# A change to a kernel

A Trainium2 kernel in raw Bass. Each change is traced through the code before it is run; then its result is given, and at the end why.

## The inputs

From the reference program:

~~~python
kernel_name = 'mk_flamingo_gated_d4_seqx_r4_ca3a4e'
~~~

The reference program's inputs, by name, type and shape:

~~~text
x: float32 [2, 1024, 256]
ctx_512: float32 [2, 64, 128]
g_xattn: float32 [4]
g_ffn: float32 [4]
L0_xattn_Wq: float32 [256, 1024]
L0_xattn_Wk: float32 [128, 1024]
L0_xattn_Wv: float32 [128, 1024]
L0_xattn_Wo: float32 [1024, 256]
L0_xattn_bo: float32 [256]
L0_ffn_Wr: float32 [256, 8]
L0_ffn_W1: float32 [8, 256, 1024]
L0_ffn_W2: float32 [8, 1024, 256]
L1_xattn_Wq: float32 [256, 256]
L1_xattn_bq: float32 [256]
L1_xattn_Wk: float32 [128, 256]
L1_xattn_bk: float32 [256]
L1_xattn_Wv: float32 [128, 256]
L1_xattn_bv: float32 [256]
L1_ffn_base_W: float32 [256, 256]
L1_ffn_base_b: float32 [256]
L1_ffn_disc_mu: float32 [8, 256]
L1_ffn_disc_sigma: float32 [8, 256]
L1_ffn_down_W: float32 [8, 256, 64]
L1_ffn_down_b: float32 [8, 64]
L1_ffn_up_W: float32 [8, 64, 256]
L1_ffn_up_b: float32 [8, 256]
L1_ffn_conv_W: float32 [8, 256, 256]
L1_ffn_conv_b: float32 [8, 256]
L2_xattn_Wq: float32 [256, 256]
L2_xattn_Wkv: float32 [512, 128]
L2_xattn_Wo: float32 [256, 256]
L2_ffn_U1: float32 [256, 64]
L2_ffn_V1: float32 [64, 1024]
L2_ffn_b1: float32 [1024]
L2_ffn_U2: float32 [1024, 64]
L2_ffn_V2: float32 [64, 256]
L2_ffn_b2: float32 [256]
L3_xattn_ln1_g: float32 [256]
L3_xattn_ln1_b: float32 [256]
L3_xattn_ln2_g: float32 [256]
L3_xattn_ln2_b: float32 [256]
L3_xattn_a1_wq: float32 [16, 256, 32]
L3_xattn_a1_wk: float32 [16, 256, 32]
L3_xattn_a1_wv: float32 [16, 256, 32]
L3_xattn_a1_li1_w: float32 [512, 256]
L3_xattn_a1_li1_b: float32 [256]
L3_xattn_a1_lnx_g: float32 [256]
L3_xattn_a1_lnx_b: float32 [256]
L3_xattn_a1_lny_g: float32 [256]
L3_xattn_a1_lny_b: float32 [256]
L3_xattn_a1_ln3_g: float32 [256]
L3_xattn_a1_ln3_b: float32 [256]
L3_xattn_a1_li2_w: float32 [256, 1024]
L3_xattn_a1_li2_b: float32 [1024]
L3_xattn_a1_li3_w: float32 [1024, 256]
L3_xattn_a1_li3_b: float32 [256]
L3_xattn_a2_wq: float32 [16, 256, 32]
L3_xattn_a2_wk: float32 [16, 128, 32]
L3_xattn_a2_wv: float32 [16, 128, 32]
L3_xattn_a2_li1_w: float32 [512, 256]
L3_xattn_a2_li1_b: float32 [256]
L3_xattn_a2_lnx_g: float32 [256]
L3_xattn_a2_lnx_b: float32 [256]
L3_xattn_a2_lny_g: float32 [128]
L3_xattn_a2_lny_b: float32 [128]
L3_xattn_a2_ln3_g: float32 [256]
L3_xattn_a2_ln3_b: float32 [256]
L3_xattn_a2_li2_w: float32 [256, 1024]
L3_xattn_a2_li2_b: float32 [1024]
L3_xattn_a2_li3_w: float32 [1024, 256]
L3_xattn_a2_li3_b: float32 [256]
L3_ffn_ln_gamma: float32 [256]
L3_ffn_ln_beta: float32 [256]
L3_ffn_router_w: float32 [256, 8]
L3_ffn_gate_up_w: float32 [8, 256, 2048]
L3_ffn_down_w: float32 [8, 1024, 256]
L3_ffn_shared_gate_up_w: float32 [256, 512]
L3_ffn_shared_down_w: float32 [256, 256]
~~~

## The kernel

This version passes the check below. Parts that the changes do not touch are left out, as marked.

~~~python
from contextlib import ExitStack
import concourse.bass as bass
from concourse import mybir
F32 = mybir.dt.float32
I32 = mybir.dt.int32
BF16 = mybir.dt.bfloat16
ALU = mybir.AluOpType
ACT = mybir.ActivationFunctionType
AX_X = mybir.AxisListType.X
P = 128
D = 256
DC = D // P
B = 2
T = 2048
TILES = T // P
PAIRS = TILES // 2
TOK = T // B
KEYS = 64
KD = 128
# ... lines 20 to 22 left out
PAIR = 2 * P
# ... lines 24 to 28 left out
def named_semaphores(nc, stage):
    taken = []
    def sem(name):
        taken.append(nc.alloc_semaphore(f"{stage}_{name}"))
        return taken[-1]
    def clear_semaphores():
        nc.clear_and_free_semaphores(taken)
        nc.all_engine_barrier()
    return sem, clear_semaphores
def make_core(nc, ctx):
    def sb(name, shape, dtype=F32):
        return ctx.enter_context(nc.sbuf_tensor(name, shape, dtype))
# ... lines 41 to 43 left out
        "xt": sb("x_features", [P, DC, T]),
        "xn": sb("xn_tokens", [P, TILES, D]),
        "ident": sb("ident", [P, P]),
        "gate_attn": sb("gate_attn", [P, 4]),
        "gate_ffn": sb("gate_ffn", [P, 4]),
        "ctx_t": sb("ctx_t", [P, B * KEYS]),
        "ctx_norm_t": sb("ctx_norm_t", [P, B * KEYS]),
        "areas": [sb(f"weights{n}", [P, words]) for n, words in enumerate(AREA_WORDS)],
        "ps": ctx.enter_context(nc.psum_tensor("banks", [P, 8, 512], F32)),
# ... lines 53 to 60 left out
        part = core["areas"][area][0:shape[0], used:used + size]
# ... lines 62 to 68 left out
    loads, needed = make(carve)
    return loads, core["nc"].alloc_semaphore(f"{name}_weights_in"), 16 * len(loads), needed
def fetch(sp, plan):
    loads, weights_in, _, _ = plan
    for dst, src in loads:
        sp.dma_start(dst, src).then_inc(weights_in, 16)
def tiles_of(tensor):
    return lambda i: tensor[:, i, :]
def pair_of(tensor, j):
    return tensor[:, 2 * j:2 * j + 2, :].rearrange("p u d -> p (u d)")
# ... lines 79 to 95 left out
def layer_norm(core, ctx, sem, name, twice=False):
    nc, ps = core["nc"], core["ps"]
    def sb(part, shape):
        return ctx.enter_context(nc.sbuf_tensor(f"{name}_{part}", shape, F32))
# ... lines 100 to 134 left out
    def turn(pe, j, src, bank=7):
        pe.wait_ge(normalised, j + 1)
        if j >= 1:
            pe.wait_ge(stored, j)
        for c in range(DC):
            for u in range(2):
                last = nc.tensor.transpose(ps[:, bank, c * PAIR + u * P:c * PAIR + (u + 1) * P],
                                           src(2 * j + u)[:, c * P:(c + 1) * P], core["ident"][:, :])
        last.then_inc(turned, 1)
    def store(act, j, dsts, bank=7):
        act.wait_ge(turned, j + 1)
        for dst, gamma, beta in dsts:
# ... lines 147 to 157 left out
    nc, ps = core["nc"], core["ps"]
    def sb(name, shape):
        return ctx.enter_context(nc.sbuf_tensor(f"open_{name}", shape, F32))
# ... lines 161 to 191 left out
    def gpsimd(pool):
        nc.gpsimd.memset(core["ident"][:, :], 0.0).then_inc(ident_zero, 1)
        pool.wait_ge(ident_zero, 1)
        nc.gpsimd.affine_select(out=core["ident"][:, :], in_=core["ident"][:, :], compare_op=ALU.not_equal,
                                fill=1.0, base=0, pattern=[[-1, P]], channel_multiplier=1).then_inc(ident_made, 1)
# ... lines 197 to 215 left out
            nc.vector.tensor_scalar(core["xn"][:, i, :], core["x"][:, i, :], mv[:, i, 0:1], rs[:, i:i + 1],
                                    ALU.subtract, ALU.mult).then_inc(x_normalised, 1)
# ... lines 218 to 221 left out
        nc.tensor.transpose(ps[:, 0, 0:P], c_in[:, :], core["ident"][:, :]).then_inc(ctx_turned, 1)
        pe.wait_ge(ctx_normalised, 1)
        nc.tensor.transpose(ps[:, 1, 0:P], c_norm[:, :], core["ident"][:, :]).then_inc(ctx_turned, 1)
# ... lines 225 to 238 left out
    nc, ps = core["nc"], core["ps"]
# ... lines 240 to 249 left out
        def sb(part, shape):
            return ctx.enter_context(nc.sbuf_tensor(f"{name}_{part}", shape, F32))
        _, weights_in, weights_total, (finish, bias_row, gb) = plan
        wq_t, wo, turns, wk, wv = finish(sb)
        sem, clear_semaphores = named_semaphores(nc, name)
        w_turned, w_stored = sem("w_turned"), sem("w_stored")
        mask_set, mask_made = sem("mask_set"), sem("mask_made")
# ... lines 257 to 259 left out
        scores_ready, centred, exped = sem("scores_ready"), sem("centred"), sem("exped")
        probs_ready, probs_turned, probs_stored = sem("probs_ready"), sem("probs_turned"), sem("probs_stored")
        out_ready, out_added = sem("out_ready"), sem("out_added")
        if narrow:
            ctx_twice_made, values_ready, values_made = sem("ctx_twice_made"), sem("values_ready"), sem("values_made")
            heads_ready, heads_stored = sem("heads_ready"), sem("heads_stored")
        (norm_measure, norm_root, norm_normalise, norm_turn, norm_store,
         norm_stored) = layer_norm(core, ctx, sem, name + "_norm")
        mask = sb("mask", [P, per])
# ... lines 269 to 272 left out
            ctx_twice = sb("ctx_twice", [P, B, 2, KEYS])
            half = sb("half", [P, 2])
            v_blk = sb("v_blk", [P, B, HEADS, width])
            heads = sb("heads", [P, 2, chunks, P])
        else:
            fold_v = sb("fold_v", [P, B, HK // P, D])
        ex = sb("ex", [P, 3, HEADS, KEYS])
        mx = sb("mx", [P, 2, HEADS])
        sm = sb("sm", [P, 2, HEADS])
        pt = sb("pt", [P, 2, HK])
# ... lines 283 to 294 left out
        before = opening(core, a, ctx, sem) if opens else {}
        with nc.Block() as block:
            @block.sync
            def _(sp):
                if opens:
                    before["sync"](sp)
                    fetch(sp, plan)
                fetch(sp, following)
# ... lines 303 to 342 left out
                        last = nc.tensor.transpose(ps[:, n % 2, q * P:(q + 1) * P], src, core["ident"][:, :])
# ... lines 344 to 376 left out
                                last = nc.tensor.matmul(ps[:, 2 * (i % 2) + h, :], core["xt"][:, dc, i * P:(i + 1) * P],
                                                        fold_q[:, b, dc, h * 512:(h + 1) * 512],
                                                        start=(dc == 0), stop=(dc == DC - 1))
# ... lines 380 to 427 left out
                        norm_turn(pe, (i - TURN) // 2, tiles_of(core["xn"]))
# ... lines 429 to 519 left out
                        norm_normalise(dve, (i - OUT - 2) // 2, out_tile, tiles_of(core["xn"]))
# ... lines 521 to 535 left out
def attention_weights(a, layout, bias, norm_out):
    def make(carve):
        loads, finish = layout(carve)
        bias_row, gb = carve([P, D]), carve([P, 2, DC])
        if bias:
            loads = loads + [(bias_row[:, :], rows(a[bias]))]
        if norm_out:
            loads = loads + [(gb[:, k, :], columns(a[n])) for k, n in enumerate(norm_out)]
        return loads, (finish, bias_row, gb)
    return make
def layout_l0(a):
    def layout(carve):
        wq, wk, wv, wo = carve([P, DC, 1024]), carve([P, 1024]), carve([P, 1024]), carve([P, 8, D])
        loads = [(wq[:, :, :], a["L0_xattn_Wq"].rearrange("(c p) n -> p c n", p=P)),
                 (wk[:, :], a["L0_xattn_Wk"]), (wv[:, :], a["L0_xattn_Wv"]),
                 (wo[:, :, :], a["L0_xattn_Wo"].rearrange("(c p) n -> p c n", p=P))]
        def finish(sb):
            wq_t = sb("wq_t", [P, 8, D])
            turns = [([wq[:, dc, c * P:(c + 1) * P] for c in (2 * q, 2 * q + 1) for dc in range(DC)],
                      wq_t[:, 2 * q:2 * q + 2, :].rearrange("p c d -> p (c d)")) for q in range(4)]
            return wq_t, wo, turns, wk, wv
        return loads, finish
    return layout
def copy_bank(nc, dst, bank_ap):
    return nc.scalar.activation(dst, bank_ap, ACT.Copy)
# ... lines 561 to 563 left out
        loads = [(wr[:, :, :], a[router].rearrange("(c p) e -> p c e", p=P))]
# ... lines 565 to 574 left out
    nc, ps = core["nc"], core["ps"]
# ... lines 576 to 579 left out
    gate = core["gate_ffn"][:, 0:1]
# ... lines 581 to 587 left out
        def sb(part, shape, dtype=F32):
            return ctx.enter_context(nc.sbuf_tensor(f"{name}_{part}", shape, dtype))
        sem, clear_semaphores = named_semaphores(nc, name)
        made, xn_sent, x_sent, shares_made = sem("made"), sem("xn_sent"), sem("x_sent"), sem("shares_made")
        raw_ready, raw_stored = sem("raw_ready"), sem("raw_stored")
        logits_ready, shifted, exped = sem("logits_ready"), sem("shifted"), sem("exped")
# ... lines 594 to 599 left out
        out_ready, y_stored, added = sem("out_ready"), sem("y_stored"), sem("added")
# ... lines 601 to 618 left out
        _, weights_in, weights_total, (wr, _, _, _) = plan
# ... lines 620 to 628 left out
                    sp.dma_start(in_tiles(xn_rows)[:, at, 0:D], core["xn"][:, at, :]).then_inc(xn_sent, 16)
# ... lines 630 to 685 left out
                        last = nc.tensor.matmul(ps[0:E, g, :], wr[:, dc, :], core["xt"][:, dc, g * 512:(g + 1) * 512],
                                                start=(dc == 0), stop=(dc == DC - 1))
# ... lines 688 to 709 left out
                def turn(t):
                    pe.wait_ge(rows_in[t], 32)
                    if t >= 1:
                        pe.wait_ge(rows_stored, t)
                    for c in range(DC):
                        for u in range(2):
                            last = nc.tensor.transpose(ps[:, 7, c * PAIR + u * P:c * PAIR + (u + 1) * P],
                                                       xr[:, t, u, c * P:(c + 1) * P], core["ident"][:, :])
                    last.then_inc(rows_turned, 1)
# ... lines 719 to 751 left out
                    norm_turn(pe, j, tiles_of(core["xn"]))
# ... lines 753 to 859 left out
    nc, ps = core["nc"], core["ps"]
    name, full, half = "l3f", TOP2_FULL, TOP2_HALF
# ... lines 862 to 867 left out
    gate = core["gate_ffn"][:, 3:4]
# ... lines 869 to 881 left out
        def sb(part, shape, dtype=F32):
            return ctx.enter_context(nc.sbuf_tensor(f"{name}_{part}", shape, dtype))
        sem, clear_semaphores = named_semaphores(nc, name)
        made, xn_sent, shares_made = sem("made"), sem("xn_sent"), sem("shares_made")
        raw_ready, raw_stored = sem("raw_ready"), sem("raw_stored")
        logits_ready, shifted, exped = sem("logits_ready"), sem("shifted"), sem("exped")
# ... lines 888 to 896 left out
        out_ready, weighed, y_stored, added = sem("out_ready"), sem("weighed"), sem("y_stored"), sem("added")
# ... lines 898 to 1076 left out
                def turn(t):
                    pe.wait_ge(rows_in[t % 2], rows_in_through(t))
                    if t >= 1:
                        pe.wait_ge(rows_stored, t)
                    for c in range(DC):
                        for u in range(units(t)):
                            last = nc.tensor.transpose(ps[:, 7, c * PAIR + u * P:c * PAIR + (u + 1) * P],
                                                       xr[:, t % 2, u, c * P:(c + 1) * P], core["ident"][:, :])
                    last.then_inc(rows_turned, 1)
# ... lines 1086 to 1368 left out
    def make(carve):
        wq, wq_t = carve([P, DC, D]), carve([P, DC, D])
        wk, wv = carve([P, D]), carve([P, D])
        bq, bk, bv = carve([P, DC]), carve([P, DC]), carve([P, D])
        loads = [(wq[:, :, :], a["L1_xattn_Wq"].rearrange("(c p) n -> p c n", p=P)), (wk[:, :], a["L1_xattn_Wk"]),
                 (wv[:, :], a["L1_xattn_Wv"]), (bq[:, :], columns(a["L1_xattn_bq"])),
                 (bk[:, :], columns(a["L1_xattn_bk"])), (bv[:, :], rows(a["L1_xattn_bv"]))]
        return loads, (wq, wq_t, wk, wv, bq, bk, bv)
    return make
def stage_one_head(core, a, plan, following):
    nc, ps = core["nc"], core["ps"]
    gate = core["gate_attn"][:, 1:2]
    BK = B * KEYS
    with ExitStack() as ctx:
        _, weights_in, weights_total, (wq, wq_t, wk, wv, bq, bk, bv) = plan
        def sb(part, shape):
            return ctx.enter_context(nc.sbuf_tensor(f"l1a_{part}", shape, F32))
# ... lines 1386 to 1403 left out
        with nc.Block() as block:
            @block.sync
            def _(sp):
                fetch(sp, following)
            @block.gpsimd
            def _(pool):
                nc.gpsimd.memset(ex[:, :, :, :, :], 0.0).then_inc(zeroed, 1)
                for j in range(PAIRS):
                    norm_root(pool, j)
# ... lines 1413 to 1494 left out
            def _(dve):
# ... lines 1496 to 1498 left out
                nc.vector.tensor_tensor(values[:, :], ps[:, 2, 0:D], bv[:, :], ALU.add).then_inc(values_made, 1)
                dve.wait_ge(fold_stored, 2)
                dve.wait_ge(zeroed, 1)
                for j in range(PAIRS + 4):
                    if 3 <= j <= PAIRS + 2:
                        norm_normalise(dve, j - 3, tiles_of(core["x"]), tiles_of(core["xn"]))
                    if 1 <= j <= PAIRS:
                        k = j - 1
                        dve.wait_ge(exped, k + 1)
# ... lines 1508 to 1513 left out
                    if j < PAIRS:
                        b = j // (PAIRS // B)
                        dve.wait_ge(scores_ready, j + 1)
                        if j >= 2:
                            dve.wait_ge(probs_turned, j - 1)
# ... lines 1519 to 1524 left out
                        nc.vector.tensor_tensor(own(j), own(j), mx[:, j % 2, :].unsqueeze(2).to_broadcast([P, 2, KEYS]),
                                                ALU.subtract).then_inc(centred, 1)
                    if 2 <= j <= PAIRS + 1:
                        k = j - 2
                        dve.wait_ge(out_ready, k + 1)
                        x2 = pair_of(core["x"], k)
                        nc.vector.scalar_tensor_tensor(x2, ps[:, 5 + k % 2, :], gate, x2, ALU.mult,
                                                       ALU.add).then_inc(out_added, 1)
                        dve.drain()
                        norm_measure(dve, k, tiles_of(core["x"]))
        clear_semaphores()
def adapter_weights(a):
    R = 64
    def make(carve):
        base = carve([P, DC, D])
        base_row = carve([P, D])
        mu, sigma = carve([E, D]), carve([E, D])
        down_b, up_b, conv_b = carve([E, R]), carve([E, D]), carve([E, D])
        loads = [(base[:, :, :], a["L1_ffn_base_W"].rearrange("(c p) d -> p c d", p=P)),
                 (base_row[:, :], rows(a["L1_ffn_base_b"])), (mu[:, :], a["L1_ffn_disc_mu"]),
                 (sigma[:, :], a["L1_ffn_disc_sigma"]), (down_b[:, :], a["L1_ffn_down_b"]),
# ... lines 1546 to 1552 stand in the diff
    with ExitStack() as ctx:
        _, weights_in, weights_total, (base, base_row, mu, sigma, down_b, up_b, conv_b) = plan
        def sb(part, shape, dtype=F32):
            return ctx.enter_context(nc.sbuf_tensor(f"l1f_{part}", shape, dtype))
        sem, clear_semaphores = named_semaphores(nc, "l1f")
        made = sem("made")
# ... lines 1559 to 1563 left out
        hid_ready, hid_stored, out_ready, out_added = sem("hid_ready"), sem("hid_stored"), sem("out_ready"), sem("out_added")
        (norm_measure, norm_root, norm_normalise, norm_turn, norm_store,
         norm_stored) = layer_norm(core, ctx, sem, "l1f_norm")
# ... lines 1567 to 1617 left out
        with nc.Block() as block:
            @block.sync
            def _(sp):
                fetch(sp, following)
            @block.gpsimd
            def _(pool):
                nc.gpsimd.memset(down[:, :, :, :], 0.0).then_inc(made, 1)
                nc.gpsimd.memset(up_t[:, :, :, :], 0.0).then_inc(made, 1)
                nc.gpsimd.memset(wide[:, 2], 1.0).then_inc(made, 1)
                nc.gpsimd.memset(down_col[:, :], 0.0).then_inc(made, 1)
                nc.gpsimd.iota(iota_e[:, :], [[1, E]], base=0, channel_multiplier=0,
# ... lines 1629 to 1634 stand in the diff
                    pool.indirect_dma_start(dst, None, src, bass.IndirectOffsetOnAxis(ap=index, axis=0),
                                            bounds_check=bound - 1, oob_is_err=False).then_inc(gathered, 16)
# ... lines 1637 to 1654 left out
            def _(pe):
# ... lines 1656 to 1669 left out
                for b in range(B):
                    last = nc.tensor.transpose(ps[0:E, 2, b * P:(b + 1) * P], hot[:, b, :], core["ident"][:, :])
                last.then_inc(hot_turned, 1)
# ... lines 1673 to 1678 stand in the diff
                    if n >= 7 + DC + 1:
                        pe.wait_ge(step_stored, n if n == 7 + DC + 1 else n - 1)
                    for go in emit:
# ... lines 1682 to 1687 stand in the diff
                        if j >= 2:
                            pe.wait_ge(hid_stored, j - 1)
                        for dc in range(DC):
                            last = nc.tensor.matmul(ps[:, 2 + j % 2, 0:PAIR], down[:, b, dc, :],
                                                    core["xt"][:, dc, PAIR * j:PAIR * (j + 1)],
                                                    start=(dc == 0), stop=(dc == DC - 1))
                        last.then_inc(hid_ready, 1)
                    if 1 <= j <= PAIRS:
                        k = j - 1
                        pe.wait_ge(hid_stored, k + 1)
                        if k >= 2:
                            pe.wait_ge(out_added, k - 1)
# ... lines 1700 to 1707 left out
                        last.then_inc(out_ready, 1)
# ... lines 1709 to 1711 left out
            def _(act):
                for dc in range(DC):
                    for b in range(B):
                        last = nc.scalar.activation(junk[:, :], core["xt"][:, dc, b * TOK:(b + 1) * TOK], ACT.Square,
                                                    accum_out=sums[:, 1, dc, b:b + 1])
                        act.drain()
                nc.scalar.activation(junk[:, 0:1], core["xt"][:, 0, 0:1], ACT.Copy).then_inc(squares_made, 1)
                act.wait_ge(inv_turned, 1)
                copy_bank(nc, inv_t[:, :, :, :].rearrange("p k c e -> p (k c e)"), ps[:, 2, 0:3 * DC * E]).then_inc(means_wide, 1)
                act.wait_ge(hot_turned, 1)
# ... lines 1722 to 1727 stand in the diff
                            down_col[0:R, :], ps[0:R, n % 2, 0:B * P].rearrange("p (b n) -> p b n", b=B)[:, :, 0], ACT.Copy)
                    else:
                        last = copy_bank(nc, dst, ps[0:rows_n, n % 2, 0:cols])
                    last.then_inc(step_stored, 1)
                for j in range(PAIRS + 3):
                    if j < PAIRS:
                        act.wait_ge(hid_ready, j + 1)
                        if j >= 2:
                            act.wait_ge(out_ready, j - 1)
# ... lines 1737 to 1741 left out
            def _(dve):
                tt, ts = nc.vector.tensor_tensor, nc.vector.tensor_scalar
                dve.wait_ge(weights_in, weights_total)
# ... lines 1745 to 1757 left out
                dve.wait_ge(made, 6)
# ... lines 1759 to 1773 left out
                tt(hot[:, :, :], cand[:, :, :], low[:, :].unsqueeze(2).to_broadcast([P, B, E]),
# ... lines 1775 to 1777 left out
                for k, (size, first_row) in enumerate(((D, 0), (D, P), (R, 0))):
                    ts(where_f[:, k, :], index[:, :], float(size), float(first_row), ALU.mult, ALU.add)
                dve.drain()
                ts(where_f[:, :, :].rearrange("p k b -> p (k b)"), where_f[:, :, :].rearrange("p k b -> p (k b)"),
# ... lines 1782 to 1787 stand in the diff
                ts(const[:, :, :], const[:, :, :], gate, None, ALU.mult).then_inc(const_made, 1)
                for j in range(PAIRS + 3):
                    if 2 <= j <= PAIRS + 1:
                        k = j - 2
                        dve.wait_ge(out_ready, k + 1)
                        dve.wait_ge(bias_added, k + 1)
                        x2 = pair_of(core["x"], k)
                        nc.vector.scalar_tensor_tensor(x2, ps[:, 4 + k % 2, :], gate, x2, ALU.mult,
                                                       ALU.add).then_inc(out_added, 1)
                        dve.drain()
                        norm_measure(dve, k, tiles_of(core["x"]))
# ... lines 1799 to 1818 stand in the diff
        u1, v1 = carve([P, DC, R]), carve([P, FC // 2, P])
        u2, v2 = carve([P, FC, R]), carve([P, D])
        b1, b2 = carve([P, FC]), carve([P, D])
        loads = [(u1[:, :, :], a["L2_ffn_U1"].rearrange("(c p) r -> p c r", p=P)),
# ... lines 1823 to 1825 left out
        loads += [(v1[s * R:(s + 1) * R, :, :], v1_sides[s]) for s in range(2)]
# ... lines 1827 to 1829 left out
def stage_low_rank(core, a, plan, following):
    nc, ps = core["nc"], core["ps"]
    gate = core["gate_ffn"][:, 2:3]
    R = 64
    with ExitStack() as ctx:
        _, weights_in, weights_total, (u1, v1, u2, v2, b1, b2) = plan
        def sb(part, shape):
            return ctx.enter_context(nc.sbuf_tensor(f"l2f_{part}", shape, F32))
        sem, clear_semaphores = named_semaphores(nc, "l2f")
        bias_made, bias_added = sem("bias_made"), sem("bias_added")
        p_ready, p_stored, hid_ready, hid_stored = sem("p_ready"), sem("p_stored"), sem("hid_ready"), sem("hid_stored")
        q_ready, q_stored, out_ready, out_added = sem("q_ready"), sem("q_stored"), sem("out_ready"), sem("out_added")
        (norm_measure, norm_root, norm_normalise, norm_turn, norm_store,
         norm_stored) = layer_norm(core, ctx, sem, "l2f_norm", twice=True)
# ... lines 1844 to 1846 left out
        with nc.Block() as block:
            @block.sync
            def _(sp):
                fetch(sp, following)
            @block.gpsimd
            def _(pool):
                pool.wait_ge(bias_made, 1)
                for j in range(PAIRS):
                    for u in range(2):
                        i = 2 * j + u
                        last = nc.gpsimd.tensor_tensor(core["x"][:, i, :], core["x"][:, i, :], b2[:, :], ALU.add)
                    last.then_inc(bias_added, 1)
                for j in range(PAIRS):
                    norm_root(pool, j)
            @block.tensor
            def _(pe):
                pe.wait_ge(weights_in, weights_total)
# ... lines 1864 to 1890 left out
                def output(k):
                    pe.wait_ge(q_stored, k + 1)
                    if k >= 1:
                        pe.wait_ge(out_added, k)
                    for u in range(2):
                        last = nc.tensor.matmul(ps[:, 5, u * D:(u + 1) * D], qr[:, k % 2, u * P:(u + 1) * P], v2[:, :],
                                                start=True, stop=True)
                    last.then_inc(out_ready, 1)
# ... lines 1899 to 1935 left out
            def _(dve):
                dve.wait_ge(weights_in, weights_total)
                nc.vector.tensor_scalar(b2[:, :], b2[:, :], gate, None, ALU.mult).then_inc(bias_made, 1)
                for j in range(PAIRS):
                    dve.wait_ge(out_ready, j + 1)
                    dve.wait_ge(bias_added, j + 1)
                    x2 = pair_of(core["x"], j)
# ... lines 1943 to 1949 left out
GROUPS = L3_HEADS // GROUP
ENTRIES = B * GROUPS
KC = TOK // P
def self_attention_scratch(nc):
# ... lines 1954 to 1956 left out
    values = dram("l3_values", [ENTRIES, P, KC, P], F32)
    heads_out = dram("l3_heads_out", [ENTRIES, P, TOK], F32)
    return parts, values, heads_out
def self_project_weights(a):
    HD = L3_HEADS * L3_WIDTH
    def make(carve):
        wq, wk, wv = carve([P, DC, HD]), carve([P, DC, HD]), carve([P, DC, HD])
        ln1 = carve([P, 2, D])
        gb = carve([P, 4, DC])
        loads = [(ln1[:, 0, :], rows(a["L3_xattn_ln1_g"])), (ln1[:, 1, :], rows(a["L3_xattn_ln1_b"]))]
        loads += [(gb[:, k, :], columns(a["L3_xattn_a1_" + n])) for k, n in enumerate(("lnx_g", "lnx_b", "lny_g", "lny_b"))]
        loads += [(w[:, c, :].rearrange("p (h d) -> p h d", h=L3_HEADS),
                   a["L3_xattn_a1_" + n].rearrange("h (c p) d -> c p h d", p=P)[c])
                  for w, n in ((wq, "wq"), (wk, "wk"), (wv, "wv")) for c in range(DC)]
        return loads, (wq, wk, wv, ln1, gb)
    return make
SLOTS = (((0, 0, 1, 1), (0, 1, 0, 1)),
         ((0, 2, 1, 2), (2, 0, 2, 1)))
LOADS = 2 * 2 * 4 + 1
def place_entries(nc, ctx):
    stack = [[[ctx.enter_context(nc.sbuf_tensor(f"l3_stack{p}{kind}{s}", [P, GROUP, TOK], BF16)) for s in range(2)]
              for kind in range(2)] for p in range(2)]
    values = ctx.enter_context(nc.sbuf_tensor("l3_values_in", [P, 2, KC, P], F32))
    return [nc.alloc_semaphore("l3_loaded0"), nc.alloc_semaphore("l3_loaded1")], stack, values
# ... lines 1981 to 1990 left out
def stage_self_project(core, a, x1, scratch, entry, plan):
    nc, ps = core["nc"], core["ps"]
    q_k_parts, v_scratch, out_scratch = scratch
    HD = L3_HEADS * L3_WIDTH
    BANKS = HD // PAIR
    with ExitStack() as ctx:
        _, weights_in, weights_total, (wq, wk, wv, ln1, gb) = plan
        def sb(part, shape, dtype=F32):
            return ctx.enter_context(nc.sbuf_tensor(f"l3p_{part}", shape, dtype))
# ... lines 2000 to 2044 left out
            def _(pool):
                norm2_root(pool, 0)
                norm2_root(pool, 1)
                for k in range(PAIRS):
                    if k + 2 < PAIRS:
                        norm2_root(pool, k + 2)
                    for m in range(2 * BANKS):
                        pool.wait_ge(mid_made, 2 * BANKS * k + m + 1)
                        nc.gpsimd.tensor_tensor(parts[k % 2][2][:, m, :], rest[:, m, :], parts[k % 2][1][:, m, :],
                                                ALU.subtract).then_inc(low_made, 1)
# ... lines 2055 to 2146 left out
def stage_self_attention(core, scratch, entry, following):
    nc, ps = core["nc"], core["ps"]
    q_k_parts, v_scratch, out_scratch = scratch
    R, W = GROUP, L3_WIDTH
# ... lines 2151 to 2179 left out
        def sb(part, shape, dtype=F32):
            return ctx.enter_context(nc.sbuf_tensor(f"l3s_{part}", shape, dtype))
# ... lines 2182 to 2346 left out
    def make(carve):
        w = carve([P, GROUPS, D])
        bias_row = carve([P, D])
        gb = carve([P, 2, DC])
        loads = [(w[:, :, :], a["L3_xattn_a1_li1_w"].rearrange("(g p) n -> p g n", p=P)),
                 (bias_row[:, :], rows(a["L3_xattn_a1_li1_b"])),
                 (gb[:, 0, :], columns(a["L3_xattn_a1_ln3_g"])), (gb[:, 1, :], columns(a["L3_xattn_a1_ln3_b"]))]
        return loads, (w, bias_row, gb)
# ... lines 2355 to 2370 left out
def stage_mlp(core, x1, xo, second, plan, following, front=None, heads_scratch=None):
# ... lines 2372 to 2375 left out
    with ExitStack() as ctx:
        _, weights_in, weights_total, (w2, b2, w3, b3, gb, ln2) = plan
        def sb(part, shape):
            return ctx.enter_context(nc.sbuf_tensor(f"{name}_{part}", shape, F32))
# ... lines 2380 to 2397 left out
        with nc.Block() as block:
# ... lines 2399 to 2515 left out
            def _(dve):
# ... lines 2517 to 2528 left out
                for j in range(PAIRS):
# ... lines 2530 to 2534 left out
                    if second:
                        nc.vector.tensor_tensor(xo2, ps[:, 4 + j % ring, :], xo2, ALU.add).then_inc(out_added, 1)
                        dve.drain()
                        x2 = pair_of(core["x"], j)
# ... lines 2539 to 2550 left out
        clear_semaphores()
def layout_l3(a):
    def layout(carve):
        HD = L3_HEADS * L3_WIDTH
        wq, wk, wv, wo = carve([P, DC, HD]), carve([P, HD]), carve([P, HD]), carve([P, HD // P, D])
        by_head = [(wk[:, :], a["L3_xattn_a2_wk"]), (wv[:, :], a["L3_xattn_a2_wv"])]
        by_head += [(wq[:, c, :], a["L3_xattn_a2_wq"][:, c * P:(c + 1) * P, :]) for c in range(DC)]
        loads = [(dst.rearrange("p (h d) -> p h d", h=L3_HEADS), src.rearrange("h p d -> p h d")) for dst, src in by_head]
        loads += [(wo[:, :, :], a["L3_xattn_a2_li1_w"].rearrange("(c p) n -> p c n", p=P))]
        def finish(sb):
            wq_t = sb("wq_t", [P, HD // P, D])
            turns = [([wq[:, dc, c * P:(c + 1) * P] for c in (2 * q, 2 * q + 1) for dc in range(DC)],
                      wq_t[:, 2 * q:2 * q + 2, :].rearrange("p c d -> p (c d)")) for q in range(2)]
            return wq_t, wo, turns, wk, wv
        return loads, finish
    return layout
def layer_3(core, a, plans):
    nc = core["nc"]
    scratch = self_attention_scratch(nc)
    with ExitStack() as ctx:
# ... lines 2571 to 2579 left out
        stage_mlp(core, x1, xo, True, plans["l3m2"], plans["l3f"])
    stage_top2(core, a, plans["l3f"])
def build_program(nc, a, out):
    a = dict(a, out=out)
    with ExitStack() as ctx:
        ctx.enter_context(nc.allow_non_contiguous_dma(reason="vectors of up to 1024 values, one per partition"))
        core = make_core(nc, ctx)
        makes = {
# ... lines 2588 to 2594 stand in the diff
            "l3m1": mlp_weights(a, "L3_xattn_a1_", False),
            "l3a": attention_weights(a, layout_l3(a), "L3_xattn_a2_li1_b", ("L3_xattn_a2_ln3_g", "L3_xattn_a2_ln3_b")),
# ... lines 2597 to 2600 left out
        plans = {name: plan_weights(core, n % 2, name, make) for n, (name, make) in enumerate(makes.items())}
        with ExitStack() as first_ctx:
            def carve(shape):
                return first_ctx.enter_context(nc.sbuf_tensor(f"l0a_weights{nc.next_id()}", shape, F32))
            loads, needed = attention_weights(a, layout_l0(a), "L0_xattn_bo", None)(carve)
            plan = (loads, nc.alloc_semaphore("l0a_weights_in"), 16 * len(loads), needed)
            stage_attention(core, a, "l0a", 64, 64 ** -0.5, plan, plans["l0f"], tiles_of(core["x"]), tiles_of(core["x"]),
# ... lines 2608 to 2616 stand in the diff
        'L0_ffn_Wr', 'L0_ffn_W1', 'L0_ffn_W2', 'L1_xattn_Wq', 'L1_xattn_bq', 'L1_xattn_Wk', 'L1_xattn_bk',
        'L1_xattn_Wv', 'L1_xattn_bv', 'L1_ffn_base_W', 'L1_ffn_base_b', 'L1_ffn_disc_mu', 'L1_ffn_disc_sigma',
        'L1_ffn_down_W', 'L1_ffn_down_b', 'L1_ffn_up_W', 'L1_ffn_up_b', 'L1_ffn_conv_W', 'L1_ffn_conv_b',
        'L2_xattn_Wq', 'L2_xattn_Wkv', 'L2_xattn_Wo', 'L2_ffn_U1', 'L2_ffn_V1', 'L2_ffn_b1', 'L2_ffn_U2', 'L2_ffn_V2',
# ... lines 2621 to 2645 left out
~~~

## The check

Each version is built for the chip and then run in the instruction-level simulator with its race detector on. The run must end, and the outputs must be finite and agree with the reference within bounds. A version can fail by a data race, a semaphore race, a deadlock, NaN or inf, wrong values, a read of memory that it has not written, or a refusal by the build. The simulator fills memory that was never written with NaN and refuses most reads of bytes that still belong to an earlier tile. The race detector takes semaphore waits and drains, with what follows from them, as order. Queue order serves between TensorE's matmuls and transposes, except in the row-tile case below; on another engine it does not order a compute instruction's write after an earlier compute instruction's read, whatever the distance. It also counts as data races, when nothing orders them, two engines on one PSUM bank and 32-partition quadrant, reads included; two matmuls from different row tiles of one tiling mode into one bank and quadrant; and two Pool instructions in which different Q7 cores both read or both write the same 16 partitions, the cores being counted from each operand's start partition. A wait on an engine's compute instruction covers its earlier compute instructions. Most reads of SBUF or PSUM bytes last written under another tensor's name are refused, padding included.

## Change 1, to the kernel above

~~~diff
--- before.py
+++ after.py
@@ -1546,7 +1546,7 @@
                  (up_b[:, :], a["L1_ffn_up_b"]), (conv_b[:, :], a["L1_ffn_conv_b"])]
         return loads, (base, base_row, mu, sigma, down_b, up_b, conv_b)
     return make
-def stage_adapter(core, a, plan, following):
+def stage_adapter(core, a, plan, following, beside):
     nc, ps = core["nc"], core["ps"]
     gate = core["gate_ffn"][:, 1:2]
     R = 64
@@ -1629,6 +1629,7 @@
                                allow_small_or_imprecise_dtypes=True).then_inc(made, 1)
                 nc.gpsimd.iota(iota_p[:, :], [[0, 1]], base=0, channel_multiplier=1,
                                allow_small_or_imprecise_dtypes=True).then_inc(made, 1)
+                beside["gpsimd"](pool)
                 pool.wait_ge(made, 6)
                 pool.wait_ge(chosen, 2)
                 def gather(dst, src, index, bound):
@@ -1673,6 +1674,7 @@
                 pe.wait_ge(hot_stored, 1)
                 for n, (emit, _, _, _) in enumerate(steps):
                     if n == 1:
+                        beside["tensor"](pe)
                         pe.wait_ge(gathered, 16 * GATHERS)
                     if n >= 2:
                         pe.wait_ge(step_stored, n - 1)
@@ -1682,6 +1684,7 @@
                         last = go(n % 2)
                     last.then_inc(step_ready, 1)
                 pe.wait_ge(step_stored, len(steps))
+                pe.wait_ge(beside["values_made"], 1)
                 for j in range(PAIRS + 3):
                     if j < PAIRS:
                         b = j // (PAIRS // B)
@@ -1722,6 +1725,8 @@
                 copy_bank(nc, hot_t[:, :, :].rearrange("e b n -> e (b n)"), ps[0:E, 2, 0:B * P]).then_inc(hot_stored, 1)
                 act.wait_ge(made, 6)
                 for n, (_, rows_n, cols, dst) in enumerate(steps):
+                    if n == 1:
+                        beside["scalar"](act)
                     act.wait_ge(step_ready, n + 1)
                     if dst is None:
                         last = nc.scalar.activation(
@@ -1782,6 +1787,7 @@
                    iota_p[:, 0:1], None, ALU.add)
                 dve.drain()
                 nc.vector.tensor_copy(where[:, :, :], where_f[:, :, :]).then_inc(chosen, 1)
+                beside["vector"](dve)
                 dve.wait_ge(step_stored, len(steps))
                 tt(const[:, :, :], const[:, :, :], base_row[:, :].unsqueeze(1).to_broadcast([P, B, D]), ALU.add)
                 dve.drain()
@@ -1799,20 +1805,261 @@
                     if 3 <= j <= PAIRS + 2:
                         norm_normalise(dve, j - 3, tiles_of(core["x"]), tiles_of(core["xn"]))
         clear_semaphores()
-def layout_l2(a):
-    def layout(carve):
-        wq_t, wkv, won = carve([P, DC, D]), carve([P, 4, KD]), carve([P, DC, D])
-        loads = [(wq_t[:, :, :], a["L2_xattn_Wq"].rearrange("(c p) d -> p c d", p=P)),
-                 (wkv[:, :, :], a["L2_xattn_Wkv"].rearrange("(c p) k -> p c k", p=P)),
-                 (won[:, :, :], a["L2_xattn_Wo"].rearrange("(c p) n -> p c n", p=P))]
-        def finish(sb):
-            wkv_t, wo = sb("wkv_t", [P, 2, D]), sb("wo", [P, DC, D])
-            turns = [([wkv[:, c, :] for c in range(4)], wkv_t[:, :, :].rearrange("p a n -> p (a n)")),
-                     ([won[:, oc, c * P:(c + 1) * P] for c in range(DC) for oc in range(DC)],
-                      wo[:, :, :].rearrange("p c n -> p (c n)"))]
-            return wq_t, wo, turns, wkv_t[:, 0, :], wkv_t[:, 1, :]
-        return loads, finish
-    return layout
+def narrow_weights(a):
+    def make(carve):
+        wq, wkv, wo = carve([P, DC, D]), carve([P, 4, KD]), carve([P, DC, D])
+        loads = [(wkv[:, :, :], a["L2_xattn_Wkv"].rearrange("(c p) k -> p c k", p=P)),
+                 (wo[:, :, :], a["L2_xattn_Wo"].rearrange("(c p) n -> p c n", p=P)),
+                 (wq[:, :, :], a["L2_xattn_Wq"].rearrange("(c p) d -> p c d", p=P))]
+        return loads, (wq, wkv, wo)
+    return make
+def prepare_narrow(core, ctx, plan):
+    nc, ps = core["nc"], core["ps"]
+    context = core["ctx_t"]
+    _, weights_in, weights_total, (wq, wkv, wo) = plan
+    def sb(part, shape):
+        return ctx.enter_context(nc.sbuf_tensor(f"l2a_{part}", shape, F32))
+    sem, clear_semaphores = named_semaphores(nc, "l2a")
+    mask_set, mask_made, half_made = sem("mask_set"), sem("mask_made"), sem("half_made")
+    w_turned, w_stored = sem("w_turned"), sem("w_stored")
+    ctx_twice_made, keys_ready, keys_made = sem("ctx_twice_made"), sem("keys_ready"), sem("keys_made")
+    values_ready, values_made = sem("values_ready"), sem("values_made")
+    mask, odd_even, half = sb("mask", [P, 8]), sb("odd_even", [P, 2]), sb("half", [P, 2])
+    wkv_t, wo_t, wq_t = sb("wkv_t", [P, 2, D]), sb("wo_t", [P, DC, D]), sb("wq_t", [P, DC, D])
+    ctx_twice = sb("ctx_twice", [P, B, 2, KEYS])
+    k_blk, v_blk, one_blk = sb("k_blk", [P, DC, B, 2 * KEYS]), sb("v_blk", [P, B, D]), sb("one_blk", [P, 32])
+    turns = [([wkv[:, c, :] for c in range(4)], wkv_t),
+             ([wo[:, oc, c * P:(c + 1) * P] for c in range(DC) for oc in range(DC)], wo_t),
+             ([wq[:, oc, c * P:(c + 1) * P] for c in range(DC) for oc in range(DC)], wq_t)]
+    def gpsimd(pool):
+        nc.gpsimd.memset(mask[:, :], 1.0).then_inc(mask_set, 1)
+        nc.gpsimd.memset(half[:, :], 1.0).then_inc(mask_set, 1)
+        pool.wait_ge(mask_set, 2)
+        nc.gpsimd.affine_select(out=mask[:, :], in_=mask[:, :], compare_op=ALU.is_ge, fill=0.0, base=0,
+                                pattern=[[-16, 8]], channel_multiplier=1).then_inc(mask_set, 1)
+        nc.gpsimd.affine_select(out=half[:, 0:1], in_=half[:, 0:1], compare_op=ALU.is_ge, fill=0.0,
+                                base=KEYS - 1, pattern=[[0, 1]], channel_multiplier=-1).then_inc(half_made, 1)
+        nc.gpsimd.affine_select(out=half[:, 1:2], in_=half[:, 1:2], compare_op=ALU.is_ge, fill=0.0,
+                                base=-KEYS, pattern=[[0, 1]], channel_multiplier=1).then_inc(half_made, 1)
+        pool.wait_ge(mask_set, 3)
+        nc.gpsimd.affine_select(out=mask[:, :], in_=mask[:, :], compare_op=ALU.is_ge, fill=0.0, base=15,
+                                pattern=[[16, 8]], channel_multiplier=-1).then_inc(mask_made, 1)
+    def tensor(pe):
+        pe.wait_ge(weights_in, weights_total)
+        for n, (srcs, _) in enumerate(turns):
+            for q, src in enumerate(srcs):
+                last = nc.tensor.transpose(ps[:, 4 + n, q * P:(q + 1) * P], src, core["ident"][:, :])
+            last.then_inc(w_turned, 1)
+        pe.wait_ge(w_stored, 1)
+        for c in range(DC):
+            last = nc.tensor.matmul(ps[:, 7, c * P:(c + 1) * P], wkv_t[:, 0, c * P:(c + 1) * P], context[:, :],
+                                    start=True, stop=True)
+        last.then_inc(keys_ready, 1)
+        pe.wait_ge(ctx_twice_made, 1)
+        pe.wait_ge(w_stored, 2)
+        for b in range(B):
+            nc.tensor.matmul(ps[:, 4 + b, 0:D], ctx_twice[:, b].rearrange("p a k -> p (a k)"), wkv_t[:, 1, :],
+                             start=True, stop=True).then_inc(values_ready, 1)
+    def scalar(act):
+        for n, (_, dst) in enumerate(turns):
+            act.wait_ge(w_turned, n + 1)
+            copy_bank(nc, dst[:, :, :].rearrange("p c n -> p (c n)"), ps[:, 4 + n, :]).then_inc(w_stored, 1)
+    def vector(dve):
+        nc.vector.tensor_copy(ctx_twice[:, :, :, :], context[:, :].rearrange("p (b k) -> p b k", b=B)
+                              .unsqueeze(2).to_broadcast([P, B, 2, KEYS])).then_inc(ctx_twice_made, 1)
+        dve.wait_ge(mask_made, 1)
+        nc.vector.tensor_reduce(odd_even[:, :], mask[:, :].rearrange("p (g e) -> p e g", e=2), AX_X, ALU.add)
+        dve.wait_ge(half_made, 2)
+        nc.vector.tensor_copy(one_blk[:, :].rearrange("p (e d) -> p e d", e=2), half[:, :].unsqueeze(2).to_broadcast([P, 2, 16]))
+        dve.drain()
+        dve.wait_ge(keys_ready, 1)
+        for c in range(DC):
+            for b in range(B):
+                last = nc.vector.tensor_tensor(
+                    k_blk[:, c, b, :].rearrange("p (e k) -> p e k", e=2),
+                    ps[:, 7, c * P + b * KEYS:c * P + (b + 1) * KEYS].unsqueeze(1).to_broadcast([P, 2, KEYS]),
+                    odd_even[:, :].unsqueeze(2).to_broadcast([P, 2, KEYS]), ALU.mult)
+        last.then_inc(keys_made, 1)
+        for b in range(B):
+            dve.wait_ge(values_ready, b + 1)
+            last = nc.vector.tensor_tensor(
+                v_blk[:, b].rearrange("p (m e d) -> p m e d", e=2, d=16),
+                ps[:, 4 + b, 0:D].rearrange("p (m e d) -> p m e d", e=2, d=16),
+                half[:, :].unsqueeze(1).unsqueeze(3).to_broadcast([P, 8, 2, 16]), ALU.mult)
+        last.then_inc(values_made, 1)
+    made = (wq_t, wo_t, k_blk, v_blk, one_blk)
+    return {"gpsimd": gpsimd, "tensor": tensor, "scalar": scalar, "vector": vector, "made": made,
+            "keys_made": keys_made, "values_made": values_made, "w_stored": w_stored,
+            "sem": sem, "clear": clear_semaphores}
+def stage_narrow(core, prepared, following):
+    nc, ps = core["nc"], core["ps"]
+    gate = core["gate_attn"][:, 2:3]
+    G = 4
+    wq_t, wo_t, k_blk, v_blk, one_blk = prepared["made"]
+    with ExitStack() as ctx:
+        def sb(part, shape):
+            return ctx.enter_context(nc.sbuf_tensor(f"l2a_{part}", shape, F32))
+        sem = prepared["sem"]
+        q_ready, q_stored = sem("q_ready"), sem("q_stored")
+        scores_ready, centred, exped = sem("scores_ready"), sem("centred"), sem("exped")
+        probs_turned, probs_stored = sem("probs_turned"), sem("probs_stored")
+        heads_ready, sums_read, heads_made = sem("heads_ready"), sem("sums_read"), sem("heads_made")
+        out_ready, out_added = sem("out_ready"), sem("out_added")
+        (norm_measure, norm_root, norm_normalise, norm_turn, norm_store,
+         norm_stored) = layer_norm(core, ctx, sem, "l2a_norm")
+        q = sb("q", [P, 2, DC, PAIR])
+        ex, mx = sb("ex", [P, 2, 2, G, 4 * KEYS]), sb("mx", [P, 2, G, 4])
+        pt = sb("pt", [P, 2, 4, 512])
+        inverse, heads = sb("inverse", [P, 512]), sb("heads", [P, 2, 2, DC, P])
+        with nc.Block() as block:
+            @block.sync
+            def _(sp):
+                fetch(sp, following)
+            @block.gpsimd
+            def _(pool):
+                for j in range(PAIRS):
+                    norm_root(pool, j)
+            @block.tensor
+            def _(pe):
+                def queries(j):
+                    if j >= 3:
+                        pe.wait_ge(sums_read, j - 2)
+                    for c in range(DC):
+                        for dc in range(DC):
+                            last = nc.tensor.matmul(ps[:, 7, c * PAIR:(c + 1) * PAIR], wq_t[:, dc, c * P:(c + 1) * P],
+                                                    core["xt"][:, dc, PAIR * j:PAIR * (j + 1)],
+                                                    start=(dc == 0), stop=(dc == DC - 1))
+                    last.then_inc(q_ready, 1)
+                def scores(j):
+                    pe.wait_ge(q_stored, j + 1)
+                    if j >= 1:
+                        pe.wait_ge(centred, 2 * j)
+                    for u in range(2):
+                        for c in range(DC):
+                            for g in range(G):
+                                lanes = slice(32 * g, 32 * (g + 1))
+                                at = (2 * u + c) * 2 * KEYS
+                                last = nc.tensor.matmul(ps[:, g, at:at + 2 * KEYS], q[lanes, j % 2, c, u * P:(u + 1) * P],
+                                                        k_blk[lanes, c, j // (PAIRS // B), :], start=True, stop=True)
+                    last.then_inc(scores_ready, 1)
+                def turn(j):
+                    for n in range(4 * j, 4 * j + 4):
+                        if n % 2 == 0:
+                            pe.wait_ge(exped, n // 2 + 1)
+                        if n >= 2:
+                            pe.wait_ge(probs_stored, n - 1)
+                        u, h = n // 2 % 2, n % 2
+                        for m in range(4):
+                            g, c = (4 * h + m) // 2, m % 2
+                            last = nc.tensor.transpose(ps[:, 4 + n % 2, m * P:(m + 1) * P],
+                                                       ex[:, j % 2, u, g, c * P:(c + 1) * P], core["ident"][:, :])
+                        last.then_inc(probs_turned, 1)
+                def values(j):
+                    pe.wait_ge(probs_stored, 4 * j + 4)
+                    if j >= 1:
+                        pe.wait_ge(out_added, j)
+                    if j >= 4:
+                        pe.wait_ge(norm_stored, j - 2)
+                    for bank, weights in ((7, None), (6, v_blk)):
+                        for u in range(2):
+                            for c in range(DC):
+                                for g in range(G):
+                                    part = 32 * (4 * c + g)
+                                    w = one_blk[:, :] if weights is None else weights[:, j // (PAIRS // B), part:part + 32]
+                                    n, m = 2 * u + g // 2, 2 * (g % 2) + c
+                                    last = nc.tensor.matmul(ps[32 * g:32 * (g + 1), bank, (2 * u + c) * P:(2 * u + c + 1) * P],
+                                                            w, pt[:, j % 2, n, m * P:(m + 1) * P], start=True, stop=True)
+                        last.then_inc(heads_ready, 1)
+                def output(j):
+                    pe.wait_ge(heads_made, j + 1)
+                    for u in range(2):
+                        for c in range(DC):
+                            last = nc.tensor.matmul(ps[:, 6, u * D:(u + 1) * D], heads[:, j % 2, u, c, :], wo_t[:, c, :],
+                                                    start=(c == 0), stop=(c == DC - 1))
+                    last.then_inc(out_ready, 1)
+                pe.wait_ge(prepared["w_stored"], 3)
+                pe.wait_ge(prepared["keys_made"], 1)
+                queries(0)
+                pe.wait_ge(prepared["values_made"], 1)
+                for j in range(PAIRS + 4):
+                    if j < PAIRS:
+                        scores(j)
+                    if j + 1 < PAIRS:
+                        pe.wait_ge(q_stored, j + 1)
+                        queries(j + 1)
+                    if 2 <= j <= PAIRS + 1:
+                        output(j - 2)
+                    if 1 <= j <= PAIRS:
+                        turn(j - 1)
+                    if j >= 4:
+                        pe.wait_ge(q_stored, min(j + 2, PAIRS))
+                        pe.wait_ge(sums_read, min(j - 1, PAIRS))
+                        norm_turn(pe, j - 4, tiles_of(core["xn"]))
+                    if 1 <= j <= PAIRS:
+                        pe.wait_ge(q_stored, min(j + 2, PAIRS))
+                        values(j - 1)
+            @block.scalar
+            def _(act):
+                def store_queries(j):
+                    act.wait_ge(q_ready, j + 1)
+                    copy_bank(nc, q[:, j % 2].rearrange("p c n -> p (c n)"), ps[:, 7, :]).then_inc(q_stored, 1)
+                def exponentials(i):
+                    act.wait_ge(centred, i + 1)
+                    tile = ex[:, i // 2 % 2, i % 2].rearrange("p g k -> p (g k)")
+                    nc.scalar.activation(tile, tile, ACT.Exp, scale=16 ** -0.5).then_inc(exped, 1)
+                store_queries(0)
+                for j in range(PAIRS + 4):
+                    if j + 1 < PAIRS:
+                        if j >= 1:
+                            act.wait_ge(scores_ready, j)
+                        store_queries(j + 1)
+                    if j < PAIRS:
+                        exponentials(2 * j)
+                    if 1 <= j <= PAIRS:
+                        for n in range(4 * (j - 1), 4 * j):
+                            act.wait_ge(probs_turned, n + 1)
+                            if j >= 3:
+                                act.wait_ge(heads_ready, 2 * (j - 2))
+                            copy_bank(nc, pt[:, (j - 1) % 2, n % 4, :], ps[:, 4 + n % 2, :]).then_inc(probs_stored, 1)
+                    if j >= 4:
+                        norm_store(act, j - 4, [(core["xt"], None, None)])
+                    if j < PAIRS:
+                        exponentials(2 * j + 1)
+            @block.vector
+            def _(dve):
+                for j in range(PAIRS + 4):
+                    for u in range(2 if j < PAIRS else 0):
+                        i = 2 * j + u
+                        if u == 0:
+                            dve.wait_ge(scores_ready, j + 1)
+                        s = ps[:, 0:G, u * 4 * KEYS:(u + 1) * 4 * KEYS].rearrange("p g (h k) -> p g h k", k=KEYS)
+                        nc.vector.tensor_reduce(mx[:, i % 2], s, AX_X, ALU.max)
+                        dve.drain()
+                        if j >= 2:
+                            dve.wait_ge(probs_turned, 4 * (j - 2) + 2 * u + 2)
+                        nc.vector.tensor_tensor(ex[:, j % 2, u].rearrange("p g (h k) -> p g h k", k=KEYS), s,
+                                                mx[:, i % 2].unsqueeze(3).to_broadcast([P, G, 4, KEYS]),
+                                                ALU.subtract).then_inc(centred, 1)
+                    if 2 <= j <= PAIRS + 1:
+                        k = j - 2
+                        dve.wait_ge(out_ready, k + 1)
+                        x2 = pair_of(core["x"], k)
+                        nc.vector.scalar_tensor_tensor(x2, ps[:, 6, :], gate, x2, ALU.mult, ALU.add).then_inc(out_added, 1)
+                        dve.drain()
+                        norm_measure(dve, k, tiles_of(core["x"]))
+                    if 3 <= j <= PAIRS + 2:
+                        norm_normalise(dve, j - 3, tiles_of(core["x"]), tiles_of(core["xn"]))
+                    if 1 <= j <= PAIRS:
+                        k = j - 1
+                        dve.wait_ge(heads_ready, 2 * k + 1)
+                        nc.vector.reciprocal(inverse[:, :], ps[:, 7, :]).then_inc(sums_read, 1)
+                        dve.drain()
+                        dve.wait_ge(heads_ready, 2 * k + 2)
+                        if k >= 2:
+                            dve.wait_ge(out_ready, k - 1)
+                        nc.vector.tensor_tensor(heads[:, k % 2].rearrange("p u c n -> p (u c n)"), ps[:, 6, :], inverse[:, :],
+                                                ALU.mult).then_inc(heads_made, 1)
+        prepared["clear"]()
 def low_rank_weights(a):
     R = 64
     def make(carve):
@@ -2588,7 +2835,7 @@
             "l0f": experts_weights(a, "L0_ffn_Wr"),
             "l1a": one_head_weights(a),
             "l1f": adapter_weights(a),
-            "l2a": attention_weights(a, layout_l2(a), None, None),
+            "l2a": narrow_weights(a),
             "l2f": low_rank_weights(a),
             "l3p": self_project_weights(a),
             "l3o": self_out_weights(a),
@@ -2608,9 +2855,10 @@
                             core["gate_attn"][:, 0:1], True, None, core["ctx_t"], opens=True)
         stage_top1(core, a, plans["l0f"], plans["l1a"])
         stage_one_head(core, a, plans["l1a"], plans["l1f"])
-        stage_adapter(core, a, plans["l1f"], plans["l2a"])
-        stage_attention(core, a, "l2a", 16, 16 ** -0.5, plans["l2a"], plans["l2f"], tiles_of(core["x"]), tiles_of(core["x"]),
-                        core["gate_attn"][:, 2:3], None, None, core["ctx_t"])
+        with ExitStack() as narrow_ctx:
+            prepared = prepare_narrow(core, narrow_ctx, plans["l2a"])
+            stage_adapter(core, a, plans["l1f"], plans["l2a"], prepared)
+            stage_narrow(core, prepared, plans["l2f"])
         stage_low_rank(core, a, plans["l2f"], plans["l3p"])
         layer_3(core, a, plans)
 _INS = ['x', 'ctx_512', 'g_xattn', 'g_ffn', 'L0_xattn_Wq', 'L0_xattn_Wk', 'L0_xattn_Wv', 'L0_xattn_Wo', 'L0_xattn_bo',
~~~

### Trace

1. Inventory, in diff order.
- `stage_adapter` gains `beside`. Its Pool part runs before the gathers. Its PE and ACT parts run at `n == 1`, and its DVE part runs after `chosen`. PE gains a wait on `values_made`.
- `layout_l2` becomes `narrow_weights`, with the same three carve shapes and a different load order.
- `prepare_narrow` is new. It has `mask`, `half`, `odd_even`, `wkv_t`, `wo_t`, `wq_t`, `ctx_twice`, `k_blk`, `v_blk` and `one_blk`, uses banks 4 to 7, and has its own semaphores.
- `stage_narrow` is new. Banks 0-3 hold scores, 4/5 turned probabilities, 6 heads and output, and 7 queries, sums and norm turns.
- `build_program` wraps the adapter and narrow stages in `narrow_ctx`.

2. Do the adapter insertions form a cycle? PE finishes step 0 (`step_ready` 1), then waits for weights, which sync fetches through `following`. ACT stores step 0 and enters its part, where it needs only `w_turned`. DVE enters after `chosen`, and Pool needs nothing. PE needs `w_stored` 1 and 2 and `ctx_twice_made`; DVE needs `keys_ready` and `values_ready`. Every one has an earlier producer, so there is no cycle.

3. Are the banks shared unsafely in the adapter? The printed steps use banks 0 and 1, and the one-hot turn uses 2. The beside part writes 4, 5 and 6, then keys into 7. Values for b=0 go to bank 4 after `w_stored` 1, and for b=1 to bank 5 after `w_stored` 2. The adapter loop later writes 2-5 and 7. Its PE waits for `values_made`, which follows the DVE reads of 7, 4 and 5. ACT's copy of bank 6 meets no printed adapter access to bank 6. This closes on `pe.wait_ge(beside["values_made"], 1)`.

4. Who writes the small operands? `mask` is memset, selected after `mask_set` 2, and selected again after 3. The columns of `half` have separate writers and `half_made` reaches 2. DVE waits for both, and `dve.drain()` covers `odd_even` before it is read. `mask[p,g]` is 1 for 16g ≤ p ≤ 16g+15, so the reduction over g gives the parity of p//16. `half` is 1 for p<64 in column 0 and p≥64 in column 1. All bytes are written before use, under their own names.

5. Layouts. `wq_t[:, c, oc*P:]` is the transpose of Wq block (oc, c), so `queries` contracts over inputs. Head 8c+2g+e sits in lanes 32g and scores columns `(2*u+c)*128 + e*64`. In `turn`, h=0 gives g 0,0,1,1 and h=1 gives 2,2,3,3. `values` reads n=2u+g//2 and m=2(g%2)+c, the same places. Its columns `32*(4*c+g)` match the heads. The arithmetic agrees.

6. Row tiles: `scores` uses lanes 32g, each into its own bank g. The Trainium skill on PSUM warns about different row tiles in one bank, and here each bank sees one row tile of that mode. `values` uses column tiles with the full contraction, on disjoint partitions. No conflict arises.

7. DVE buffers. `mx[i%2]` is rewritten at i+2, after the drain of i+1. `ex[j%2]` at j=2, u=0 waits for `probs_turned` 2, and at u=1 for 4; those are turns of pair 0. `inverse` has drains between uses. `heads[k%2]` at k=2 waits for `out_ready` 1. These are ordered.

8. ACT and `pt`: at ACT j=3, `pt[:,0]` is rewritten after `heads_ready` 4-2=2, that is, after both groups of values(0). `q[:,0]` for store_queries(2) at j=1 waits for `scores_ready` 1. Both close.

9. Bank 6: values(j) waits for `out_added` j, and output(j) waits for `heads_made` j+1. For j=0, 4 and 7 the previous reader is covered in each case.

10. Bank 7, early trips. PE j=0: queries(1) follows `q_stored` 1. j=1: queries(2) follows `q_stored` 2, then values(0) waits for `q_stored` 3. j=2: queries(3) waits for `sums_read` 1. j=3: queries(4) waits for `sums_read` 2, and values(2) waits for `q_stored` 5. All are ordered.

11. Bank 7, PE j=4, where the norm turns begin. `norm_turn(pe, j - 4, ...)` has default `bank=7` and turns pair 0 after `q_stored` 6 and `sums_read` 3. Then `values(3)` writes bank 7, starting with `for bank, weights in ((7, None), (6, v_blk))`. ACT must read the turned pair in `norm_store(act, 0, ...)`, also bank 7 by default. What makes PE wait for that read?

12. Waits before values(3): `q_stored` min(6,8)=6; `probs_stored` 16; `out_added` 3; and `if j >= 4: pe.wait_ge(norm_stored, j - 2)`, which is skipped because here j is 3. In `norm_turn` itself the wait on `stored` starts at j ≥ 1, so pair 0 has none.

13. Could another wait imply the store? ACT at j=4 issues store_queries(5) (`q_stored` 6), exponentials(8), four probability copies ending at `probs_stored` 16, and only then `norm_store` of pair 0. So both ACT counts PE waits for come before the norm read. `out_added` 3 comes from DVE j=4 (k=2), which waits for scores, turns and output(2). DVE's visible waits up to that point include none on that store. No visible chain reaches the ACT read.

14. Comparison with later trips: values(4) at PE j=5 follows norm_turn(1) and waits for `norm_stored` 2, exactly the store of pair 1. values(7) at j=8 waits for 5, the store of norm_turn(4). At j=9 to 11 no values follow, and `stored` guards the turns. So of the `values` trips only values(3) is open: it would need count 1 and has no wait. The internals of `norm_store` are partly left out, but it waits for `turned` and its default bank is 7.

15. Is anything met before it? PE j=4 gets `sums_read` 3 from DVE j=3, whose needs (output(1), values(2)) are met at PE j=3, so no hang precedes it. SBUF growth in the adapter is about 11 KiB; the total cannot be formed, because area sizes are left out.

16. Forecast: ACT reads bank 7 for pair 0's normalised features while PE may write the softmax sums of pair 3 into the same bank and quadrants, with no order between them. It would be reported as a data race on every schedule, and wrong `xt` values could only come as a consequence. The remaining uncertainty is the unprinted space total.

Verdict before the run: it fails with a data race (chance of passing: 7 in 100).

### Result

The version failed with a data race.

~~~text
PsumBankConflict: PSUM bank conflict (core 0): PE WRITE(banks) and the earlier Activation READ(banks) both use PSUM bank 7, partitions 0-31, and nothing orders them: the earlier instruction is Activation instruction #256 and engine PE is only synchronized with Activation instructions through #255.
Prior Instruction I-4622 : ACT Activation wait:S[l2a_l2a_norm_turned]>=1 out=[dt.float32@x_features_set:[[4096, 128], [2048, 2], [1, 256]]] in=[dt.float32@banks_set+3584:[[4096, 128], [1, 512]], 0, 1, 0] func=ActivationFunctionType.Copy  update:S[l2a_l2a_norm_stored]++1
Current Instruction I-4134 :  PE Matmult wait:S[l2a_out_added]>=3 out=[dt.float32@banks_set+3584:[[4096, 32], [1, 128]]] in=[dt.float32@l2a_pt_set+2048:[[4096, 128], [1, 128]], dt.float32@l2a_one_blk_set:[[32, 128], [1, 32]]] start_tensor_calc=True stop_tensor_calc=True tile_size=(128, 32) tile_position=(0, 0) 
~~~

## Trying a fix

Steps 11 to 14 found this fault. Activation instruction #256 is pair 0's norm read of bank 7, adding to `l2a_l2a_norm_stored`; the PE write under `out_added` >= 3 is `values(3)`, synchronized only through #255. Its guard `if j >= 4` must start at 3, where `j - 2` already gives 1.

~~~diff
--- before.py
+++ after.py
@@ -1959,5 +1959,5 @@
                     if j >= 1:
                         pe.wait_ge(out_added, j)
-                    if j >= 4:
+                    if j >= 3:
                         pe.wait_ge(norm_stored, j - 2)
                     for bank, weights in ((7, None), (6, v_blk)):
~~~

`values(3)` now waits for `norm_stored` 1, which pair 0's store supplies before PE overwrites bank 7. The store needs only `norm_turn(0)` and probability copies fed by `turn(3)`, all issued earlier by PE, so no cycle forms. Later trips keep their counts, and no space is added. Recounting the other bank, `pt`, `ex` and `heads` reuses found no second gap. The risk left is a hidden fault in later trips or left-out lines. Chance of passing: 90 in 100.

The patched version passed the check.

The run confirms the one-threshold patch in the simulator; it was not run on a chip. It cures the fault and gives up only the overlap of `values(3)` with pair 0's store. The forecast's "needs only" is false: ACT first runs `store_queries(j + 1)` and `exponentials(2 * j)`, the latter waiting for `centred` 9. PE issued the work these need, `queries(5)`, `scores(4)` and `turn(2)`, earlier, so no cycle follows.

## Why change 1 failed

The deciding rule, that PE and ACT must be ordered on one bank and quadrant, stands in the check and in the Trainium skill's PSUM page. The norm's own `stored` wait orders one turn after the previous store only. Before the change, `stage_narrow` and its softmax sums in bank 7 did not exist, so neither did this second writer.

A chip would be exposed too: by that page an overlap raises `PSUM_COLLISION` and can return wrong data, and an early matmul could overwrite columns not yet copied. Not run on a chip.

The trace in hindsight. Steps 11 to 13 decided it, and they hold, as does step 14's finding that, of the `values` trips, `values(3)` is the one open. Steps 11 and 14 rested partly on the unprinted body of `norm_store`; the message settles it, showing one Activation that reads bank 7 and adds 1 to `norm_stored`. Step 15 left the SBUF total open; the version reached the simulator, so it fitted. The patched version passed, so no second fault was hidden behind this one in the check.

To carry over. When a software-pipelined loop gives one PSUM bank two uses, compute the first trip at which the second use begins in the inner function's own index. Check that the guard's threshold includes that trip, here `values(j - 1)` at `j == 4`.
